# A change to a kernel

A Trainium2 kernel in raw Bass. Each change is traced through the code before it is run; then its result is given, and at the end why.

## The inputs

From the reference program:

~~~python
kernel_name = 'mk_decoder_postln_d1_seqx_r4_f1f54d'
~~~

The reference program's inputs, by name, type and shape:

~~~text
x: float32 [2, 512, 1024]
ctx_4096: float32 [2, 1024, 1024]
L0_attn_qkv_w: float32 [12288, 1024]
L0_attn_out_w: float32 [1024, 4096]
L0_attn_gate_w: float32 [4096, 1024]
L0_attn_norm_w: float32 [4096]
L0_xattn_x1_scale: float32 [1]
L0_xattn_x1_zp: float32 [1]
L0_xattn_x2_scale: float32 [1]
L0_xattn_x2_zp: float32 [1]
L0_ffn_up: float32 [16, 64, 256]
L0_ffn_down: float32 [16, 256, 64]
L0_ffn_perm: int32 [1024]
~~~

## The kernel

This version passes the check below. Parts that the changes do not touch are left out, as marked.

~~~python
import concourse.bass as bass
from concourse import mybir
from contextlib import ExitStack
F32 = mybir.dt.float32
F16 = mybir.dt.float16
BF16 = mybir.dt.bfloat16
I32 = mybir.dt.int32
ALU = mybir.AluOpType
ACT = mybir.ActivationFunctionType
P = 128
B, S, D = 2, 512, 1024
KT = D // P
ST = S // P
H, HD = 32, 128
GH = 2
NG = H // GH
HT = S // 2
CTX = 1024
FH, FD, FM = 16, 64, 256
FP = FH * FD // P
HALF = 512
W_SCALE = 64.0
G_SCALE = 1.0 / 16.0
EPS = 1e-5
Q_MAX = 255.0
Q_MID = 128.0
ROUND = 1.5 * 2.0 ** 23
LAYER_IDX, N_LAYERS = 1, 32
NSTAGE = 5
NH = 8
POOL_SUMS = (0, 2, 4)
QT = KT // 2
BLK = QT * P
PRODUCTS = {1: (0, 0, 0), 2: (1, 1, 0), 3: (6, 3, 1), 4: (3, 6, 2), 5: (2, 2, 1), 6: (4, 4, 1), 7: (5, 5, 2)}
UNITS = (0, 1, 2, 3)
LAST_UNITS = (0, 2, 1, 3)
AHEAD = 2
LAG = 3
BEHIND = 3
STAGGER = (1, 1)
SCORE_GROUPS = ((0,), (1, 3), (2,))
S_OFF = {0: 0, 1: S, 3: 2 * S - P, 2: 2 * S}
N_SCORES = sum(S - P * j for j in range(ST))
SEMAPHORES = (
    ["const_in", "ones_set", "quant_set", "x_hi", "x_lo", "w_hi", "w_lo", "sig", "silu", "qkv_hi", "qkv_lo",
     "gate_sig", "score_mm", "decayed", "s_hi", "s_lo", "attend_mm", "sq", "gated", "g_hi", "g_lo", "ssq", "out_mm",
     "acc", "ctx_scaled", "ctx_clamped", "row_mm", "row", "norm_mm", "norm_var", "norm_eps", "norm_rstd",
     "resid", "stats", "aggr", "var_eps", "rstd", "shift", "normed", "q1_scaled", "q1_clamped", "q1_n", "q1_tmm",
     "q1_t", "rsum_mm", "rsum", "rowed", "x_mm", "x_acc", "t_mm", "t_copy", "ffn_in", "up_mm", "gelu", "down_mm", "y", "sum_act", "sum1", "sq_pool", "sum2", "sq_last", "total_mm", "mean", "mean2", "var", "var_c",
     "inv", "rs", "y_sub", "y_pool", "y_mul", "stored", "bits_set", "x_t1", "x_t3", "x_t2", "x_t4", "pair_sum",
     "prod_mm", "seeded", "p7_copied", "u3", "c22", "v_mm", "v_copied", "v_sub", "v_turned"]
    + ["stashed", "stash_out"] + [f"ctx_in{b}" for b in range(B)] + [f"pair_in{i}" for i in range(2)] + [f"xm_in{i}" for i in range(4)]
    + [f"raw_in{i}" for i in range(NSTAGE)] + [f"raw_out{i}" for i in range(NSTAGE)]
    + [f"decay_in{i}" for i in range(2)]
    + [f"gathered{b}_{p}" for b in range(B) for p in range(FP)]
)
HELD = ("held", 0)
class Ring:
    def __init__(self, slots, free_at):
        self.slots, self.free_at, self.at = list(slots), free_at, 0
    def take(self):
        assert any(self.free_at[slot] is not HELD for slot in self.slots)
        while self.free_at[self.slots[self.at]] is HELD:
            self.at = (self.at + 1) % len(self.slots)
        slot, self.at = self.slots[self.at], (self.at + 1) % len(self.slots)
        token, self.free_at[slot] = self.free_at[slot], HELD
        return slot, slot, token
    def give(self, slot, token):
        self.free_at[slot] = token
    def join(self, other):
        self.slots += other.slots
class Plan:
    def __init__(self):
        self.steps, self.value = [], {}
        self.bank_free = [None] * 8
        self.ring, self.main_ring, self.aring = (Ring(r, self.bank_free) for r in (range(3), range(3, 7), range(7, 8)))
# ... lines 77 to 80 left out
        self.vo_free, self.vo_ready, self.late_ready = None, [], None
        self.ffn_w = None
        self.t_mm, self.t_seeded, self.t_p7, self.t_u3, self.t_c22, self.s7_free = {}, None, None, None, None, None
        self.qk_done, self.qk_free = {}, None
        self.gate_done, self.gate_free = {}, [None] * GH
        self.sig_at, self.sig_free = 0, [None, None]
        self.decay_ready, self.decay_free = {}, [None, None]
        self.v_done, self.v_hl_free = [None, None], [None, None]
        self.v_units_free = None
        self.s_ready, self.s_free = None, None
        self.g_done, self.g_free = {}, [None, None]
        self.ssq_done, self.acc_done = ("ones_set", 1), {}
        self.ctx_done, self.stash = [None, None], None
        self.row_done, self.row_free = [None, None], None
        self.q1n_free, self.q1t_free = {}, {}
# ... lines 96 to 101 left out
    def tick(self, name, by=1):
        self.value[name] = self.value.get(name, 0) + by
        return name, self.value[name]
    def add(self, kind, **fields):
        fields["kind"] = kind
        self.steps.append(fields)
        return fields
    def load(self, b, s):
        i, slot, free = self.raw.take()
        self.add("load", b=b, s=s, slot=slot, free=free)
        return i, self.tick(f"raw_in{slot}", 16)
    def load_ffn_weights(self, free):
        for name in ("up", "down"):
            self.add("ffn_load", name=name, free=free)
            self.ffn_w = self.tick("ffn_in", 16)
    def stash_scale(self):
        item = self.stash = self.unsplit.pop(0)
        self.add("stash_scale", slot=item["slot"], landed=item["landed"])
        item["scaled"] = self.tick("ctx_scaled")
    def stash_round(self):
        item = self.stash
        _, b, i = item["what"]
        clamped = self.tick("ctx_clamped")
        self.add("stash_round", b=b, i=i, slot=item["slot"], scaled=item["scaled"], clamped=clamped,
                 done=self.tick("stashed"))
        self.pair_slot_free[item["slot"]] = self.tick("stash_out", 16)
    def load_ctx(self, b, free):
        for i in range(2):
            self.add("ctx_load", b=b, i=i, free=free[i], stashed=("stash_out", self.value["stash_out"]))
            self.ctx_done[b] = self.tick(f"ctx_in{b}", 16)
    def load_pair(self, what):
        slot = self.loads % 2
        self.loads += 1
        self.add("pair_load", what=what, slot=slot, free=self.pair_slot_free[slot])
        landed = self.tick(f"pair_in{slot}", 16)
        self.unsplit.append(dict(what=what, slot=slot, landed=landed))
# ... lines 138 to 148 left out
        lo = self.tick("w_lo")
# ... lines 150 to 154 left out
            self.pairs_split += 1
            self.unsplit.pop(0)
    def split_vo(self, part):
        item = self.unsplit[0]
        late = item["what"] == ("o", NG - 1)
        self.add("vo_split", part=part, slot=item["slot"], ready=item["landed"], late=late,
                 free=self.t_mm[6] if late else self.vo_free, hi=self.tick("w_hi"))
        lo = self.tick("w_lo")
        if late:
            self.late_ready = lo
        else:
            self.vo_ready = [lo] if part == 0 else [self.vo_ready[0], lo]
        if part == 1:
            self.pair_slot_free[item["slot"]] = lo
            self.unsplit.pop(0)
    def product(self, i):
        wp = self.pairs % 2
        block, x, bank = PRODUCTS[i]
        free = {1: self.bank_free[0], 7: self.bank_free[2], 2: self.t_seeded, 6: self.t_seeded, 5: self.t_u3,
                4: self.t_u3, 3: self.t_c22}[i]
# ... lines 175 to 177 left out
        mm = self.t_mm[i] = self.tick("prod_mm")
# ... lines 179 to 182 left out
    def seed(self):
        self.add("seed", mm=self.t_mm[1], free=self.bank_free[1])
        self.t_seeded = self.tick("seeded")
    def copy_p7(self):
        self.add("copy_p7", mm=self.t_mm[7], free=self.s7_free)
        self.t_p7 = self.tick("p7_copied")
    def add_u3(self):
        self.add("u3", mm=self.t_mm[6], p7=self.t_p7)
        self.t_u3 = self.tick("u3")
    def add_c22(self):
        self.add("c22", mm=self.t_mm[5])
        self.t_c22 = self.tick("c22")
    def result(self, r):
        place, sign = ((0, 1.0), (1, 1.0), (2, -1.0), (None, -1.0))[r]
        return self.t_c22 if r == 3 else self.t_mm[(2, 3, 4)[r]], place, sign
    def release(self, place, token):
        if place is None:
            self.s7_free = token
        else:
            self.bank_free[place] = token
    def gate_out(self, r):
        done, place, sign = self.result(r)
        self.add("gate_out", r=r, done=done, place=place, sign=sign, free=self.gate_free[r // 2])
        self.gate_done[r // 2] = self.tick("gate_sig")
        self.release(place, self.gate_done[r // 2])
    def silu(self, done, place, sign, dst, dst_free):
        gi = self.sig_at % 2
        self.sig_at += 1
        st = self.add("silu", done=done, place=place, sign=sign, gi=gi, sig_free=self.sig_free[gi], sig=self.tick("sig"),
                      silu=self.tick("silu"), dst=dst, free=dst_free, hi=self.tick("qkv_hi"))
        self.sig_free[gi] = st["silu"]
        return self.tick("qkv_lo")
    def qk_out(self, which, r):
        done, place, sign = self.result(r)
        lo = self.silu(done, place, sign, (which, r), self.qk_free)
        self.release(place, lo)
        self.qk_done[(which, r // 2)] = lo
    def v_out(self, r):
        done, place, sign = self.result(r)
        lo = self.silu(done, place, sign, ("v_unit", r), self.v_units_free)
        self.release(place, lo)
        self.add("v_turn", r=r, ready=lo, free=max(self.v_hl_free))
        self.v_done = [self.tick("v_turned", 16)] * B
        self.vo_free = self.v_done[0]
    def begin_v(self, b):
        (_, bank0, free0), (_, bank1, free1) = self.main_ring.take(), self.main_ring.take()
        return dict(b=b, banks=(bank0, bank1), free=(free0, free1), mm=[None, None])
    def part_v(self, v, part):
        b, half, x = v["b"], part % 2, (0, 2, 1, 3)[part]
        met = x in self.x_block_met
        self.x_block_met.add(x)
        before = (v["free"][0], v["free"][1], v.get("copied"), v.get("sub"))[part]
        mm = self.tick("v_mm")
        self.add("v_part", part=part, b=b, bank=v["banks"][half], block=x, before=before, w=self.vo_ready[part // 2],
                 x=None if met else self.x_block[x])
        if part == 0:
            v["gi"] = self.sig_at % 2
            self.sig_at += 1
            self.add("v_copy", bank=v["banks"][0], mm=mm, gi=v["gi"], free=self.sig_free[v["gi"]])
            v["copied"] = self.tick("v_copied")
        elif part == 1:
            self.add("v_sub", bank=v["banks"][1], mm=mm, gi=v["gi"], copied=v["copied"])
            v["sub"] = self.sig_free[v["gi"]] = self.tick("v_sub")
        else:
            v["mm"][half] = self.vo_free = mm
    def end_v(self, v, half):
        bank = v["banks"][half]
        self.v_done[v["b"]] = self.silu(v["mm"][half], bank, 1.0, ("v", v["b"], half), self.v_hl_free[v["b"]])
        self.main_ring.give(bank, self.v_done[v["b"]])
    def values(self, b):
        v = self.begin_v(b)
        self.part_v(v, 0)
        self.part_v(v, 1)
        self.part_v(v, 2)
        self.end_v(v, 0)
        self.part_v(v, 3)
        self.end_v(v, 1)
    def scores(self, n, unit):
        h, b = n * GH + unit // 2, unit % 2
        st = self.add("scores", h=h, b=b, qk=max(self.qk_done[("q", unit // 2)], self.qk_done[("k", unit // 2)]),
                      s_free=self.s_free, decay=self.decay_ready[h % 2], parts=[])
        for _ in SCORE_GROUPS:
            i, bank, free = self.main_ring.take()
            part = dict(bank=bank, free=free, mm=self.tick("score_mm"), decayed=self.tick("decayed"),
                        hi=self.tick("s_hi"))
            self.s_ready = self.tick("s_lo")
            self.main_ring.give(bank, self.s_ready)
            st["parts"].append(part)
        self.qk_free = part["mm"]
        self.decay_free[h % 2] = part["decayed"]
    def attend(self, n, unit):
        h, b = n * GH + unit // 2, unit % 2
        i, bank, free = self.aring.take()
        gi = self.sig_at % 2
        self.sig_at += 1
        st = self.add("attend", h=h, b=b, bank=bank, free=free, s=self.s_ready, v=self.v_done[b], gi=gi,
                      mm=self.tick("attend_mm"), sq_free=self.sig_free[gi], sq=self.tick("sq"),
                      gate=self.gate_done[h % GH], gated=self.tick("gated"), g_free=self.g_free[b],
                      hi=self.tick("g_hi"), ssq_before=self.ssq_done)
        self.s_free = st["mm"]
        self.v_hl_free[b] = st["mm"]
        self.gate_free[h % GH] = st["gated"]
        self.g_done[(h % GH, b)] = self.tick("g_lo")
        self.aring.give(bank, self.g_done[(h % GH, b)])
        self.ssq_done = self.sig_free[gi] = self.tick("ssq")
    def out(self, n, b, s, half):
        i, bank, free = self.main_ring.take()
        st = self.add("out", n=n, b=b, s=s, half=half, bank=bank, free=free, w=self.vo_ready[1] if n < NG - 1 else self.late_ready,
                      gated=max(self.g_done[(i, b)] for i in range(GH)), mm=self.tick("out_mm"),
                      before=self.acc_done.get((b, s, half)))
        self.acc_done[(b, s, half)] = self.tick("acc")
        self.main_ring.give(bank, self.acc_done[(b, s, half)])
        self.g_free[b] = st["mm"]
        if n < NG - 1:
            self.vo_free = self.v_units_free = st["mm"]
    def load_decay(self, h):
        slot = h % 2
        self.add("decay", h=h, free=self.decay_free[slot])
        self.decay_ready[slot] = self.tick(f"decay_in{slot}", 16)
    def x_split(self, block):
        self.add("x_split", block=block, hi=self.tick("x_hi"))
        self.x_block[block] = self.tick("x_lo")
    def context_row(self, b):
        st = self.add("context_row", b=b, ready=self.ctx_done[b], row_free=self.row_free, parts=[])
        for _ in range(2):
            i, bank, free = self.ring.take()
            part = dict(bank=bank, free=free, mm=self.tick("row_mm"))
            self.row_done[b] = self.tick("row")
            self.ring.give(i, self.row_done[b])
            st["parts"].append(part)
    def norm(self, s, b, ready):
        self.add("stats", b=b, s=s, ready=ready, stats=self.tick("stats"), aggr=self.tick("aggr"),
                 eps=self.tick("var_eps"), rstd=self.tick("rstd"))
        yield None
        st = self.add("normalise", b=b, s=s, rstd=("rstd", self.steps_rstd(b, s)), shift=self.tick("shift"))
        yield self.tick("normed")
    def steps_rstd(self, b, s):
        return next(st["rstd"][1] for st in reversed(self.steps) if st["kind"] == "stats" and (st["b"], st["s"]) == (b, s))
    def rows_tile(self, b, s):
        i, bank, free = self.ring.take()
        st = self.add("row_scale", b=b, s=s, bank=bank, free=free, ssq=self.ssq_done, mm=self.tick("norm_mm"),
                      var=self.tick("norm_var"))
# ... lines 325 to 328 left out
        st = self.add("residual", b=b, s=s, slot=j, rs=rs, landed=landed, acc=self.acc_done[(b, s, 1)])
        done = self.tick("resid")
# ... lines 331 to 333 left out
        j, slot, free = self.raw.take()
        st = self.add("quantise", b=b, s=s, slot=slot, free=free, x=x1, scaled=self.tick("q1_scaled"),
                      clamped=self.tick("q1_clamped"), dst_free=self.q1n_free[(b, s % 2)])
# ... lines 337 to 339 left out
        i, bank, free = self.ring.take()
        st = self.add("q1_transpose", b=b, s=s, bank=bank, free=free, q1n=q1n, mm=self.tick("q1_tmm"),
                      dst_free=self.q1t_free[(b, s % 2)])
# ... lines 343 to 348 left out
        i, bank, free = self.ring.take()
        st = self.add("row_sum", b=b, s=s, bank=bank, free=free, q1t=q1t, ctx=self.ctx_done[b],
                      mm=self.tick("rsum_mm"), rsum=self.tick("rsum"), row=self.row_done[b])
        self.ring.give(i, st["rsum"])
        rowed = self.tick("rowed")
        st = self.add("ctx_product", b=b, s=s, rowed=rowed, parts=[])
        for _ in range(2):
# ... lines 356 to 363 left out
        j, slot, free = self.raw.take()
        st = self.add("x2_store", b=b, s=s, slot=slot, free=free, x2=x2, parts=[])
        for _ in range(2):
# ... lines 367 to 391 left out
        to_sum, to_total, totals, done = [], [], [], []
# ... lines 393 to 439 left out
        def total():
            if not to_total:
                return
            i, p, y, sq = to_total.pop(0)
            first, last = not totals, p == FP - 1
            if first:
                totals.extend(self.ring.take() for _ in range(2))
            self.add("total", b=b, p=p, i=i, y=y, sq=sq, first=first, last=last, banks=[t[1] for t in totals],
                     free=[t[2] for t in totals] if first else [None, None], sums=list(self.sum_free[b]))
            done[:] = self.tick("total_mm"), self.tick("total_mm")
            self.sq_last_free[i] = done[1]
# ... lines 451 to 462 left out
        st = self.add("last_stats", b=b, banks=[t[1] for t in totals], sum1=done[0], sum2=done[1],
                      mean=self.tick("mean"), mean2=self.tick("mean2"), var=self.tick("var"), var_c=self.tick("var_c"),
                      inv=self.tick("inv"))
# ... lines 466 to 476 left out
                self.tick("stored", 16)
            yield
def main_part(plan):
    items = [("v", 0), ("gate", 0), ("q", 0), ("k", 0)]
    for n in range(1, NG - 1):
        items += [("gate", n), ("q", n), ("o", n - 1)]
        if n <= B * KT // 2:
            items += [("ctx", (n - 1) // QT, (n - 1) % QT)]
        items += [("k", n), ("vt", n)]
    n = NG - 1
    items += [("gate", n), ("q", n), ("v", n), ("k", n), ("o", n - 1), ("o", n)]
    items.reverse()
    def load_next():
        if items:
            plan.load_pair(items.pop())
    def split_pair(part):
        if plan.unsplit and plan.unsplit[0]["what"][0] in ("gate", "q", "k", "vt"):
            plan.split_pair(part)
            if part == 2:
                load_next()
    def split_vo():
        plan.split_vo(0)
        plan.split_vo(1)
        load_next()
    def stash_round():
        plan.stash_round()
        load_next()
    def x_load(block):
        plan.add("x_load", block=block)
        plan.tick(f"xm_in{block}", 16)
    def x_sum(name):
        plan.add(name)
        plan.tick(name)
# ... lines 510 to 547 left out
    plan.x_split(6)
    def product_pair(kind, n, slots):
        def out(r):
            if kind == "v":
                plan.v_out(r)
            elif kind != "gate":
                plan.qk_out(kind, r)
        def fill(place):
            for f in slots.get(place, ()):
                f()
        fill("start")
        plan.product(1)
        plan.seed()
        fill("p1")
        plan.product(7)
        plan.copy_p7()
        fill("p7")
        plan.product(2)
        out(0)
        fill("p2")
        plan.product(6)
        plan.add_u3()
        fill("p6")
        plan.product(5)
        plan.add_c22()
        out(3)
        fill("p5")
        plan.product(4)
        out(2)
        fill("p4")
        plan.product(3)
        out(1)
        fill("p3")
    for n in range(NG):
        first, last, stash = n == 0, n == NG - 1, 0 < n <= B * KT // 2
        def score(i):
            return lambda: plan.scores(n - 1, UNITS[i])
        def attend(i):
            return lambda: plan.attend(n - 1, UNITS[i])
        def out(*js):
            return [lambda j=j: plan.out(n - 1, j // 8, j // 2 % 4, j % 2) for j in js]
        def part(i):
            return lambda: split_pair(i)
        def value(b):
            return lambda: plan.values(b)
        def gate(r):
            return lambda: plan.gate_out(r)
        product_pair("gate", n, {
# ... lines 596 to 600 left out
        } if first else {
            "start": [score(0)],
            "p1": [part(0)],
            "p7": [attend(0), score(1)],
            "p2": [part(1)],
            "p6": [attend(1), score(2), gate(0)],
            "p5": [part(2)],
            "p4": [attend(2), score(3)],
            "p3": [gate(1), split_vo] + ([plan.stash_scale] if stash else []),
        })
        gate_rest = [gate(3), gate(2)]
        product_pair("q", n, {"p1": gate_rest, "p7": [part(0)], "p6": [part(1)], "p4": [part(2)]} if first else {
            "p1": [attend(3)] + gate_rest + [value(0)],
            "p7": [part(0)],
            "p6": [part(1)],
            "p4": [part(2)],
            "p3": [value(1)],
        } if last else {
            "p1": [attend(3)] + out(0, 1) + gate_rest + ([stash_round] if stash else []),
            "p7": [part(0)],
            "p6": out(2, 3) + [part(1)],
            "p5": out(4, 5),
            "p4": [part(2)] + out(6, 7),
            "p3": out(8, 9, 10, 11, 12, 13, 14, 15),
        })
        if not first:
            plan.load_decay(n * GH)
            plan.load_decay(n * GH + 1)
        product_pair("k", n, {
            "p1": [split_vo],
            "p6": out(0, 1),
        } if last else {"p2": [part(0)], "p5": [part(1)], "p3": [part(2)]})
        if not (first or last):
            product_pair("v", n, {"p2": [part(0)], "p5": [part(1)], "p3": [part(2)]})
def final_part(plan):
    n = NG - 1
    products_over = plan.t_mm[3]
    for slot in range(NSTAGE):
        plan.raw.free_at[slot] = plan.tmp_free if slot == 4 else plan.pair_slot_free[slot // 2]
    late = plan.unsplit[0]["slot"]
    def out(n, *js):
        for j in js:
            plan.out(n, j // 8, j // 2 % 4, j % 2)
    def run(*phases, until):
        done = set()
        while not until(done):
            for phase, steps in phases:
                for _ in range(steps):
                    if phase not in done and not until(done):
                        try:
                            next(phase)
                        except StopIteration:
                            done.add(phase)
    def some(phase, steps):
        for _ in range(steps):
            next(phase, None)
# ... lines 657 to 659 left out
        plan.raw.free_at[slot] = plan.pair_slot_free[late]
# ... lines 661 to 677 left out
    plan.row_free = plan.qk_free
    plan.q1t_free = {(b, i): plan.qk_free for b in range(B) for i in range(2)}
    plan.q1n_free = {(b, i): max(plan.gate_free) for b in range(B) for i in range(2)}
# ... lines 681 to 685 left out
    plan.sum_free[0] = list(plan.sig_free)
    plan.sq_last_free[:] = plan.decay_free
    plan.sqf_free = plan.s7_free
# ... lines 689 to 692 left out
    for _ in range(FP):
# ... lines 694 to 696 left out
    plan.sum_free[1] = [plan.q1n_free[(0, 0)], plan.q1n_free[(0, 1)]]
# ... lines 698 to 702 left out
def make_plan():
    plan = Plan()
    main_part(plan)
    final_part(plan)
    return plan
class Chip:
    def __init__(self, nc, stack, dram):
        def sb(name, shape, dt):
            return stack.enter_context(nc.sbuf_tensor(name, shape, dt))
        self.dram = dram
        self.sem = {n: stack.enter_context(nc.semaphore(n)) for n in SEMAPHORES}
# ... lines 714 to 718 left out
        self.vo = sb("w_vo", [P, 2, 2 * D], F16)
# ... lines 720 to 723 left out
        self.s_hl = sb("scores_split", [P, 2, N_SCORES], F16)
# ... lines 725 to 756 left out
        self.q1_t = [[k_flat[:, i * D:(i + 1) * D].bitcast(BF16).rearrange("p (k s) -> p k s", k=KT)
                      for i in (2 * b, 2 * b + 1)] for b in range(B)]
        self.q1_n = [[self.gates[:, b, i].bitcast(BF16) for i in range(2)] for b in range(B)]
        self.sums = ([t[:, :] for t in self.sig32], [self.gates[:, 0, i] for i in range(2)])
        v_flat = self.v_hl[:, :, :, :, :, :, :].rearrange("p h n b i g d -> p (h n b i g d)")
        self.hid = [v_flat[:, i * 2 * S:(i + 1) * 2 * S].bitcast(F32) for i in range(4)]
        self.v_units = self.vo[:, :, :].rearrange("p n m -> p (n m)")
        self.hid += [self.g_hl[b][:, i].rearrange("p n s -> p (n s)").bitcast(F32) for b in range(B) for i in range(GH)]
        self.banks = [stack.enter_context(nc.psum_tensor(f"bank{i}", [P, HALF], F32)) for i in range(8)]
        self.s1, self.z1, self.s2, self.z2 = (self.quant_sb[:, i:i + 1] for i in range(4))
        (self.inv1, self.inv2, self.c1, self.c2, self.s12, self.c1s, self.c2s,
         self.kc) = (self.qc[:, i:i + 1] for i in range(8))
    def pair_source(self, what):
# ... lines 770 to 782 left out
    def pair_blocks(self, part, slot, wp):
        blocks = (slice(0, 2), slice(2, 4), slice(4, 7))[part]
        src = self.sums_pair[:, :] if part == 2 else self.raw_pair[:, slot, blocks]
        return src.rearrange("p c m -> p (c m)"), [self.wp[:, wp, n, blocks].rearrange("p c m -> p (c m)")
                                                    for n in range(2)]
    def stash_of(self, slot):
        raw = self.raw_pair[:, slot].rearrange("p c m -> p (c m)").rearrange("p (k d) -> p k d", k=2)
        return raw, raw.bitcast(BF16)[:, :, 0:D]
    def vo_part(self, part, slot, late):
        src = self.raw_pair[:, slot, 2 * part:2 * part + 2].rearrange("p c m -> p (c m)")
        dst = self.vo_late if late else self.vo
        return src, [dst[:, n, part * D:(part + 1) * D] for n in range(2)]
    def x_source(self, block):
        first, last = slice(0, QT), slice(QT, KT)
        return {0: (self.x2p[0][:, first, :], 1.0, "xm_in0", 16), 1: (self.x2p[0][:, last, :], 1.0, "xm_in3", 16),
                2: (self.t1_32, 1.0, "x_t1", 1), 3: (self.x2p[1][:, last, :], 1.0, "xm_in2", 16),
                4: (self.t2_32, -1.0, "x_t2", 1), 5: (self.x2p[1][:, first, :], 1.0, "x_t3", 1),
                6: (self.x2p[0][:, last, :], 1.0, "x_t4", 1)}[block]
    def placed(self, place):
        return self.s7[:, :] if place is None else self.banks[place][:, :]
    def split_target(self, dst):
        if dst[0] == "v":
            return [self.v_hl[:, dst[2], n, dst[1]].rearrange("p i g d -> p (i g d)") for n in range(2)]
        if dst[0] == "v_unit":
            return [self.v_units[:, (2 * dst[1] + n) * S:(2 * dst[1] + n + 1) * S] for n in range(2)]
        name, r = dst
        return [self.units[name][:, r // 2, n, :, r % 2 * HT:(r % 2 + 1) * HT] for n in range(2)]
    def gate_at(self, st):
        return self.gates[:, st["h"] % GH, st["b"]]
    def small_of(self, st):
        return self.small[:, st["b"] * ST + st["s"]]
    def stats_of(self, st):
        return self.stats[:, st["b"] * ST + st["s"]]
def like(ap, dst):
    return ap if len(dst.shape) == 2 else ap.rearrange("p (b s) -> p b s", b=B)
def until(engine, sem, token):
    if token is not None:
        engine.wait_ge(sem[token[0]], token[1])
def sync_program(sp, c, plan):
    sem = c.sem
    for st in plan.steps:
        kind = st["kind"]
        if kind == "load":
            until(sp, sem, st["free"])
            sp.dma_start(c.raw[st["slot"]][:, :], c.dram["x_n"][st["b"], st["s"]]).then_inc(sem[f"raw_in{st['slot']}"], 16)
        elif kind == "ffn_load":
            until(sp, sem, st["free"])
# ... lines 830 to 832 left out
            until(sp, sem, st["free"])
            sp.dma_start(c.decay_sb[slot][:, :], c.dram["decay"][st["h"]]).then_inc(sem[f"decay_in{slot}"], 16)
        elif kind == "pair_load":
            slot = st["slot"]
            until(sp, sem, st["free"])
            sp.dma_start(c.raw_pair[:, slot].rearrange("p (h c) m -> p h (c m)", h=GH),
                         c.pair_source(st["what"])).then_inc(sem[f"pair_in{slot}"], 16)
        elif kind == "v_turn":
            r = st["r"]
            sp.wait_ge(sem["qkv_lo"], st["ready"][1])
            until(sp, sem, st["free"])
            sp.dma_start(c.v_hl[:, r % 2, :, :, :, 1 - r // 2].rearrange("p n b i d -> p (n b i) d"),
                         c.v_units[:, 2 * r * S:2 * (r + 1) * S], transpose=True).then_inc(sem["v_turned"], 16)
        elif kind == "stash_round":
            sp.wait_ge(sem["stashed"], st["done"][1])
            sp.dma_start(c.dram["ctx16"][st["b"]][:, st["i"] * 2 * D:(st["i"] + 1) * 2 * D].rearrange("p (k d) -> p k d", k=2),
                         c.stash_of(st["slot"])[1]).then_inc(sem["stash_out"], 16)
        elif kind == "ctx_load":
            b, i = st["b"], st["i"]
            until(sp, sem, st["free"])
            sp.wait_ge(sem["stash_out"], st["stashed"][1])
            sp.dma_start(c.ctx_block[b][i], c.dram["ctx16"][b][:, i * 4 * D:(i + 1) * 4 * D]
                         ).then_inc(sem[f"ctx_in{b}"], 16)
        elif kind == "x_load":
            b, half = ((0, 0), (1, 0), (1, 1), (0, 1))[st["block"]]
            ks = slice(half * QT, (half + 1) * QT)
            sp.dma_start(c.x2p[b][:, ks, :], c.dram["x_t"][:, ks, b * S:(b + 1) * S]
                         ).then_inc(sem[f"xm_in{st['block']}"], 16)
def three(pe, out, pairs):
    n = 3 * len(pairs)
    m = 0
    for (a_hi, a_lo), (b_hi, b_lo) in pairs:
        for a, b in ((a_hi, b_hi), (a_hi, b_lo), (a_lo, b_hi)):
            m += 1
            last = pe.matmul(out, a, b, start=m == 1, stop=m == n)
    return last
def tensor_program(pe, c, plan):
    sem = c.sem
    for st in plan.steps:
        kind = st["kind"]
        b = st.get("b")
        if kind == "dummy":
            pe.wait_ge(sem["ones_set"], 1)
            pe.matmul(c.banks[1][:, :], c.ones16[:, :], c.ssq[:, 0, :].bitcast(BF16)[:, 0:S], start=True,
                      stop=True).then_inc(sem["bits_set"])
        elif kind == "product":
            i, wp = st["i"], st["wp"]
            block, x, place = PRODUCTS[i]
            bank, fresh = c.banks[place], i in (1, 7)
            until(pe, sem, st["free"])
            until(pe, sem, st["x"])
            pe.wait_ge(sem["w_lo"], st["w"][1])
            for k in range(QT):
# ... lines 886 to 889 left out
                mm = pe.matmul(bank[:, :], w_lo, x_hi, start=False, stop=k == QT - 1, skip_group_check=not fresh)
            mm.then_inc(sem["prod_mm"])
        elif kind == "v_part":
            part = st["part"]
            bank, first, ks = c.banks[st["bank"]], part < 2, part // 2 * QT
            w = c.vo[:, :, :].rearrange("p n (k m) -> p n k m", k=KT)
            until(pe, sem, st["before"])
            until(pe, sem, st["x"])
            pe.wait_ge(sem["w_lo"], st["w"][1])
            for i in range(2):
                cols, out = slice((2 * b + i) * P, (2 * b + i + 1) * P), bank[:, i * GH * HD:(i + 1) * GH * HD]
                plain = first and i == 0
                for k in range(QT):
# ... lines 903 to 906 left out
                    mm = pe.matmul(out, x_lo, w_hi, start=False, stop=k == QT - 1, skip_group_check=True)
            mm.then_inc(sem["v_mm"])
        elif kind == "scores":
            q, k = (c.units[name][:, st["h"] % GH, :, b] for name in ("q", "k"))
            pe.wait_ge(sem["qkv_lo"], st["qk"][1])
            for group, part in zip(SCORE_GROUPS, st["parts"]):
                until(pe, sem, part["free"])
# ... lines 914 to 917 left out
                    width += n
                mm.then_inc(sem["score_mm"])
        elif kind == "attend":
            bank = c.banks[st["bank"]]
            until(pe, sem, st["free"])
            pe.wait_ge(sem["s_lo"], st["s"][1])
            until(pe, sem, st["v"])
            for j in range(ST):
                at = slice(S_OFF[j], S_OFF[j] + S - P * j)
                vh, vl = (c.v_hl[:, j // 2, n, b, j % 2, st["h"] % GH] for n in range(2))
                sh, sl = c.s_hl[:, 0, at], c.s_hl[:, 1, at]
                pe.matmul(bank[:, j * P:S], vh, sh, start=j == 0, stop=False)
                pe.matmul(bank[:, j * P:S], vh, sl, start=False, stop=False)
                mm = pe.matmul(bank[:, j * P:S], vl, sh, start=False, stop=j == ST - 1)
            mm.then_inc(sem["attend_mm"])
        elif kind == "out":
            cols, outs = slice(st["s"] * P, (st["s"] + 1) * P), st["half"] * HALF
            w = c.vo if st["n"] < NG - 1 else c.vo_late
            until(pe, sem, st["free"])
            pe.wait_ge(sem["w_lo"], st["w"][1])
            pe.wait_ge(sem["g_lo"], st["gated"][1])
            three(pe, c.banks[st["bank"]][:, :],
                  [((c.g_hl[b][:, i, 0, cols], c.g_hl[b][:, i, 1, cols]),
                    [w[:, n, i * D + outs:i * D + outs + HALF] for n in range(2)])
                   for i in range(GH)]).then_inc(sem["out_mm"])
        elif kind == "context_row":
            pe.wait_ge(sem["quant_set"], 1)
            pe.wait_ge(sem[f"ctx_in{b}"], st["ready"][1])
            for half, part in enumerate(st["parts"]):
                bank, outs = c.banks[part["bank"]], slice(half * HALF, (half + 1) * HALF)
                until(pe, sem, part["free"])
# ... lines 949 to 951 left out
        elif kind == "row_scale":
            cols = slice(st["s"] * P, (st["s"] + 1) * P)
            until(pe, sem, st["free"])
            pe.wait_ge(sem["ssq"], st["ssq"][1])
            pe.matmul(c.banks[st["bank"]][:, 0:1], c.ssq[:, b, cols], c.ones32[:, 0:1], start=True,
                      stop=True).then_inc(sem["norm_mm"])
        elif kind == "q1_transpose":
            ps, src = c.banks[st["bank"]][:, :].bitcast(BF16), c.q1_n[b][st["s"] % 2]
            until(pe, sem, st["free"])
# ... lines 961 to 965 left out
        elif kind == "row_sum":
            bank, qt = c.banks[st["bank"]], c.q1_t[b][st["s"] % 2]
            until(pe, sem, st["free"])
            pe.wait_ge(sem["q1_t"], st["q1t"][1])
            pe.wait_ge(sem[f"ctx_in{b}"], st["ctx"][1])
            for k in range(KT):
                mm = pe.matmul(bank[:, 0:1], qt[:, k, :], c.ones16[:, 0:1], start=k == 0, stop=k == KT - 1)
# ... lines 973 to 977 left out
                until(pe, sem, part["free"])
# ... lines 979 to 981 left out
        elif kind == "x2_store":
            x = c.acc[b][:, st["s"], :]
            pe.wait_ge(sem["normed"], st["x2"][1])
            for half, part in enumerate(st["parts"]):
                bank = c.banks[part["bank"]]
                until(pe, sem, part["free"])
                for k in range(4):
                    cols = slice((half * 4 + k) * P, (half * 4 + k + 1) * P)
                    mm = pe.transpose(bank[:, k * P:(k + 1) * P], x[:, cols], c.ident32[:, :])
                mm.then_inc(sem["t_mm"])
        elif kind == "up":
            pe.wait_ge(sem[st["x"][0]], st["x"][1])
            pe.wait_ge(sem["ffn_in"], st["w"][1])
            for a in range(2):
                rows, at = slice(a * FD, (a + 1) * FD), st["p"] * FM + st["mc"] * P
                until(pe, sem, st["free"][a])
                pe.matmul(c.banks[st["banks"][a]][:, :], c.up_sb[rows, at:at + P], c.x2p[b][rows, st["p"], :], start=True,
                          stop=True).then_inc(sem["up_mm"])
        elif kind == "down":
            p, mc, bank = st["p"], st["mc"], c.banks[st["bank"]]
            until(pe, sem, st["free"])
# ... lines 1003 to 1007 left out
        elif kind == "total":
            y, sq, first = c.x2p[b][:, st["p"], :], c.decay_sb[st["i"]][:, :], st["first"]
            tot1, tot2 = (c.banks[i][:, :] for i in st["banks"])
            until(pe, sem, st["free"][0])
            until(pe, sem, st["free"][1])
# ... lines 1013 to 1017 left out
            pe.wait_ge(sem["y"], st["y"][1])
            pe.matmul(tot1, c.ones32[:, :], y, start=first and not st["last"], stop=st["last"]).then_inc(sem["total_mm"])
            pe.wait_ge(sem["sq_last"], st["sq"][1])
            pe.matmul(tot2, c.ones32[:, :], sq, start=first and not st["last"], stop=st["last"]).then_inc(sem["total_mm"])
def scalar_program(act, c, plan):
    sem, d = c.sem, c.dram
    for dst, src in ((c.nw_sb, "norm_w"), (c.ident32, "ident"), (c.perm_sb, "perm"),
                     (c.quant_sb, "quant")):
        act.dma_start(dst[:, :], d[src]).then_inc(sem["const_in"], 16)
    for st in plan.steps:
        kind = st["kind"]
        b = st.get("b")
        if kind == "pair_split":
            src, (hi, _) = c.pair_blocks(st["part"], st["slot"], st["wp"])
            until(act, sem, st["free"])
            act.wait_ge(sem[st["ready"][0]], st["ready"][1])
            act.activation(hi, src, ACT.Copy, scale=W_SCALE).then_inc(sem["w_hi"])
        elif kind == "vo_split":
            src, (hi, _) = c.vo_part(st["part"], st["slot"], st["late"])
            until(act, sem, st["free"])
            act.wait_ge(sem[st["ready"][0]], st["ready"][1])
            act.activation(hi, src, ACT.Copy, scale=W_SCALE).then_inc(sem["w_hi"])
        elif kind == "x_split":
            src, sign, name, value = c.x_source(st["block"])
            src = src.rearrange("p k s -> p (k s)") if len(src.shape) == 3 else src
            act.wait_ge(sem[name], value)
            act.activation(c.xb[:, st["block"], 0].rearrange("p k s -> p (k s)"), src, ACT.Copy,
                           scale=sign).then_inc(sem["x_hi"])
        elif kind == "seed":
            act.wait_ge(sem["prod_mm"], st["mm"][1])
            until(act, sem, st["free"])
            act.activation(c.banks[1][:, :], c.banks[0][:, :], ACT.Copy).then_inc(sem["seeded"])
        elif kind == "copy_p7":
            act.wait_ge(sem["prod_mm"], st["mm"][1])
            until(act, sem, st["free"])
            act.activation(c.s7[:, :], c.banks[2][:, :], ACT.Copy).then_inc(sem["p7_copied"])
        elif kind == "gate_out":
            r = st["r"]
            act.wait_ge(sem[st["done"][0]], st["done"][1])
            until(act, sem, st["free"])
            dst = c.gates[:, r // 2, :, r % 2 * HT:(r % 2 + 1) * HT]
            act.activation(dst, like(c.placed(st["place"]), dst), ACT.Sigmoid,
                           scale=st["sign"] / W_SCALE).then_inc(sem["gate_sig"])
        elif kind == "v_copy":
            act.wait_ge(sem["v_mm"], st["mm"][1])
            until(act, sem, st["free"])
            act.activation(c.sig32[st["gi"]][:, :], c.banks[st["bank"]][:, :], ACT.Copy).then_inc(sem["v_copied"])
        elif kind == "silu":
            src, dst = c.placed(st["place"]), c.split_target(st["dst"])[0]
            act.wait_ge(sem[st["done"][0]], st["done"][1])
            until(act, sem, st["sig_free"])
            act.activation(c.sig32[st["gi"]][:, :], src, ACT.Sigmoid, scale=st["sign"] / W_SCALE).then_inc(sem["sig"])
            act.wait_ge(sem["silu"], st["silu"][1])
            until(act, sem, st["free"])
            act.activation(dst, like(src, dst), ACT.Copy).then_inc(sem["qkv_hi"])
        elif kind == "scores":
            for group, part in zip(SCORE_GROUPS, st["parts"]):
                width, at = sum(S - P * j for j in group), S_OFF[group[0]]
                act.wait_ge(sem["decayed"], part["decayed"][1])
                until(act, sem, st["s_free"])
                act.activation(c.s_hl[:, 0, at:at + width], c.banks[part["bank"]][:, 0:width], ACT.Copy,
                               scale=1.0).then_inc(sem["s_hi"])
        elif kind == "attend":
            bank = c.banks[st["bank"]]
            act.wait_ge(sem["attend_mm"], st["mm"][1])
            until(act, sem, st["sq_free"])
            act.activation(c.sig32[st["gi"]][:, :], bank[:, :], ACT.Square).then_inc(sem["sq"])
            act.wait_ge(sem["gated"], st["gated"][1])
            until(act, sem, st["g_free"])
            act.activation(c.g_hl[b][:, st["h"] % GH, 0], bank[:, :], ACT.Copy, scale=G_SCALE).then_inc(sem["g_hi"])
        elif kind == "stash_scale":
            src, _ = c.stash_of(st["slot"])
# ... lines 1090 to 1099 left out
            until(act, sem, st["free"])
# ... lines 1101 to 1106 left out
                           c.banks[st["bank"]][:, :].bitcast(BF16), ACT.Copy).then_inc(sem["q1_t"])
# ... lines 1108 to 1145 left out
    def split_low(src, scale, hi, lo):
        return dve.scalar_tensor_tensor(out=lo, in0=src, scalar=scale, in1=hi, op0=ALU.mult, op1=ALU.subtract)
# ... lines 1148 to 1405 left out
def decoder_program(nc, dram):
    plan = make_plan()
    with ExitStack() as stack:
        c = Chip(nc, stack, dram)
        sync_program(nc.sync, c, plan)
        tensor_program(nc.tensor, c, plan)
        scalar_program(nc.scalar, c, plan)
        vector_program(nc.vector, c, plan)
        gpsimd_program(nc.gpsimd, c, plan)
def kernel(x, ctx_4096, L0_attn_qkv_w, L0_attn_out_w, L0_attn_gate_w, L0_attn_norm_w, L0_xattn_x1_scale,
# ... lines 1416 to 1419 left out
    def rows(a):
        return np.ascontiguousarray(a)
# ... lines 1422 to 1446 left out
    dram = {n: nc.dram_tensor(n, a.shape, mybir.dt.from_np(a.dtype), kind="ExternalInput").ap() for n, a in data.items()}
    dram["out"] = [nc.dram_tensor(f"out_t{b}", (D, S), F32, kind="ExternalOutput").ap() for b in range(B)]
    dram["ctx16"] = [nc.dram_tensor(f"ctx16_{b}", (P, KT * D), BF16, kind="Internal").ap() for b in range(B)]
    dram["scratch"] = [nc.dram_tensor(f"x2_t{b}", (D, S), F32, kind="Internal").ap() for b in range(B)]
# ... lines 1451 to 1454 left out
~~~

## The check

Each version is built for the chip and then run in the instruction-level simulator with its race detector on. The run must end, and the outputs must be finite and agree with the reference within bounds. A version can fail by a data race, a semaphore race, a deadlock, NaN or inf, wrong values, a read of memory that it has not written, or a refusal by the build. The simulator fills memory that was never written with NaN and refuses most reads of bytes that still belong to an earlier tile.

## Change 1, to the kernel above

~~~diff
--- before.py
+++ after.py
@@ -86,7 +86,6 @@
         self.sig_at, self.sig_free = 0, [None, None]
         self.decay_ready, self.decay_free = {}, [None, None]
         self.v_done, self.v_hl_free = [None, None], [None, None]
-        self.v_units_free = None
         self.s_ready, self.s_free = None, None
         self.g_done, self.g_free = {}, [None, None]
         self.ssq_done, self.acc_done = ("ones_set", 1), {}
@@ -219,11 +218,14 @@
         self.qk_done[(which, r // 2)] = lo
     def v_out(self, r):
         done, place, sign = self.result(r)
-        lo = self.silu(done, place, sign, ("v_unit", r), self.v_units_free)
+        lo = self.silu(done, place, sign, ("v_unit", r), self.s_free if r == 0 else self.vo_free)
         self.release(place, lo)
         self.add("v_turn", r=r, ready=lo, free=max(self.v_hl_free))
         self.v_done = [self.tick("v_turned", 16)] * B
-        self.vo_free = self.v_done[0]
+        if r == 0:
+            self.s_free = self.v_done[0]
+        if r == 1:
+            self.vo_free = self.v_done[0]
     def begin_v(self, b):
         (_, bank0, free0), (_, bank1, free1) = self.main_ring.take(), self.main_ring.take()
         return dict(b=b, banks=(bank0, bank1), free=(free0, free1), mm=[None, None])
@@ -294,7 +296,7 @@
         self.main_ring.give(bank, self.acc_done[(b, s, half)])
         self.g_free[b] = st["mm"]
         if n < NG - 1:
-            self.vo_free = self.v_units_free = st["mm"]
+            self.vo_free = st["mm"]
     def load_decay(self, h):
         slot = h % 2
         self.add("decay", h=h, free=self.decay_free[slot])
@@ -480,9 +482,10 @@
     items = [("v", 0), ("gate", 0), ("q", 0), ("k", 0)]
     for n in range(1, NG - 1):
         items += [("gate", n), ("q", n), ("o", n - 1)]
+        items += [("k", n)]
         if n <= B * KT // 2:
             items += [("ctx", (n - 1) // QT, (n - 1) % QT)]
-        items += [("k", n), ("vt", n)]
+        items += [("vt", n)]
     n = NG - 1
     items += [("gate", n), ("q", n), ("v", n), ("k", n), ("o", n - 1), ("o", n)]
     items.reverse()
@@ -498,7 +501,8 @@
         plan.split_vo(0)
         plan.split_vo(1)
         load_next()
-    def stash_round():
+    def stash():
+        plan.stash_scale()
         plan.stash_round()
         load_next()
     def x_load(block):
@@ -579,7 +583,7 @@
         out(1)
         fill("p3")
     for n in range(NG):
-        first, last, stash = n == 0, n == NG - 1, 0 < n <= B * KT // 2
+        first, last, stashing = n == 0, n == NG - 1, 0 < n <= B * KT // 2
         def score(i):
             return lambda: plan.scores(n - 1, UNITS[i])
         def attend(i):
@@ -606,7 +610,7 @@
             "p6": [attend(1), score(2), gate(0)],
             "p5": [part(2)],
             "p4": [attend(2), score(3)],
-            "p3": [gate(1), split_vo] + ([plan.stash_scale] if stash else []),
+            "p3": [gate(1), split_vo],
         })
         gate_rest = [gate(3), gate(2)]
         product_pair("q", n, {"p1": gate_rest, "p7": [part(0)], "p6": [part(1)], "p4": [part(2)]} if first else {
@@ -616,22 +620,33 @@
             "p4": [part(2)],
             "p3": [value(1)],
         } if last else {
-            "p1": [attend(3)] + out(0, 1) + gate_rest + ([stash_round] if stash else []),
+            "p1": [attend(3)] + out(0, 1) + gate_rest,
             "p7": [part(0)],
             "p6": out(2, 3) + [part(1)],
             "p5": out(4, 5),
-            "p4": [part(2)] + out(6, 7),
-            "p3": out(8, 9, 10, 11, 12, 13, 14, 15),
+            "p4": [part(2)],
         })
         if not first:
             plan.load_decay(n * GH)
             plan.load_decay(n * GH + 1)
-        product_pair("k", n, {
+        product_pair("k", n, {"p2": [part(0)], "p5": [part(1)], "p3": [part(2)]} if first else {
             "p1": [split_vo],
             "p6": out(0, 1),
-        } if last else {"p2": [part(0)], "p5": [part(1)], "p3": [part(2)]})
+        } if last else {
+            "p1": out(6, 7) + ([stash] if stashing else []),
+            "p2": [part(0)],
+            "p6": out(8, 9),
+            "p5": [part(1)] + out(10, 11),
+            "p3": [part(2)],
+        })
         if not (first or last):
-            product_pair("v", n, {"p2": [part(0)], "p5": [part(1)], "p3": [part(2)]})
+            product_pair("v", n, {
+                "p1": out(12, 13),
+                "p2": [part(0)],
+                "p6": out(14, 15),
+                "p5": [part(1)],
+                "p3": [part(2)],
+            })
 def final_part(plan):
     n = NG - 1
     products_over = plan.t_mm[3]
@@ -760,7 +775,9 @@
         self.sums = ([t[:, :] for t in self.sig32], [self.gates[:, 0, i] for i in range(2)])
         v_flat = self.v_hl[:, :, :, :, :, :, :].rearrange("p h n b i g d -> p (h n b i g d)")
         self.hid = [v_flat[:, i * 2 * S:(i + 1) * 2 * S].bitcast(F32) for i in range(4)]
-        self.v_units = self.vo[:, :, :].rearrange("p n m -> p (n m)")
+        vo_flat = self.vo[:, :, :].rearrange("p n m -> p (n m)")
+        self.v_units = [self.s_hl[:, :, :].rearrange("p n s -> p (n s)")[:, 0:2 * S]]
+        self.v_units += [vo_flat[:, i * 2 * S:(i + 1) * 2 * S] for i in range(3)]
         self.hid += [self.g_hl[b][:, i].rearrange("p n s -> p (n s)").bitcast(F32) for b in range(B) for i in range(GH)]
         self.banks = [stack.enter_context(nc.psum_tensor(f"bank{i}", [P, HALF], F32)) for i in range(8)]
         self.s1, self.z1, self.s2, self.z2 = (self.quant_sb[:, i:i + 1] for i in range(4))
@@ -804,7 +821,7 @@
         if dst[0] == "v":
             return [self.v_hl[:, dst[2], n, dst[1]].rearrange("p i g d -> p (i g d)") for n in range(2)]
         if dst[0] == "v_unit":
-            return [self.v_units[:, (2 * dst[1] + n) * S:(2 * dst[1] + n + 1) * S] for n in range(2)]
+            return [self.v_units[dst[1]][:, n * S:(n + 1) * S] for n in range(2)]
         name, r = dst
         return [self.units[name][:, r // 2, n, :, r % 2 * HT:(r % 2 + 1) * HT] for n in range(2)]
     def gate_at(self, st):
@@ -842,7 +859,7 @@
             sp.wait_ge(sem["qkv_lo"], st["ready"][1])
             until(sp, sem, st["free"])
             sp.dma_start(c.v_hl[:, r % 2, :, :, :, 1 - r // 2].rearrange("p n b i d -> p (n b i) d"),
-                         c.v_units[:, 2 * r * S:2 * (r + 1) * S], transpose=True).then_inc(sem["v_turned"], 16)
+                         c.v_units[r], transpose=True).then_inc(sem["v_turned"], 16)
         elif kind == "stash_round":
             sp.wait_ge(sem["stashed"], st["done"][1])
             sp.dma_start(c.dram["ctx16"][st["b"]][:, st["i"] * 2 * D:(st["i"] + 1) * 2 * D].rearrange("p (k d) -> p k d", k=2),
~~~

### Trace

1. The hunks, in order.
   - `__init__`: drops `v_units_free`.
   - `v_out`: the silu guard becomes `self.s_free if r == 0 else self.vo_free`. After the turn, r=0 sets `s_free`, and r=1 sets `vo_free`, both to a `v_turned` token.
   - `out`: sets only `vo_free`.
   - `items`: the k pair moves before the ctx pair.
   - `stash`: scale, round and load become one function; the loop flag is renamed `stashing`.
   - Slots: the stash moves from gate p3/q p1 to k p1. Outs 6-15 move from the q product to k (6-11) and v (12-15).
   - `Chip`: `v_units[0]` becomes the first 2*S of flattened `s_hl`; units 1-3 take `vo` elements 0-3071.
   - `split_target` and `v_turn` index that list.

2. Shapes. `N_SCORES` is 512+384+256+128 = 1280, so `s_hl` has 2560 fp16 elements per partition and `[:, 0:2 * S]` is 0-1023, all in the hi half. `vo` has 2*2048 = 4096 elements and three units use 3072. Each unit is [128, 1024], as `c.v_units[:, 2 * r * S:2 * (r + 1) * S]` was. The lo write `n * S:(n + 1) * S` stays inside it. The transpose source is still SBUF, 2-byte, 128 partitions, and issued from SP, with the same destination. No bytes are added. This closes.

3. Pair order. Do the splits meet the right item? For n=1 the queue is gate, q, o0, k, ctx, vt, then gate 2. The gate product splits q1 at p1, p2 and p5; p3 runs `split_vo` on o0. The q product splits k1 at p7, p6 and p4. In the k product, p1 runs `stash`, which pops ctx, and p2, p5, p3 split vt. The v product splits gate 2. Every pop matches. For n=9 `B * KT // 2` = 8 makes `stashing` false and no ctx item exists, so k is followed by vt. For n=15 the last branch is unchanged: v pair split between k and o, as the item list has it. Each popped pair is followed by one `load_next`, and `stash_round` sets `pair_slot_free` before that load. The FIFO keeps slots alternating. This closes.

4. Do the outs still cover all sixteen parts? q: 0-5; k: 6-11; v: 12-15. Each appears once, for n from 1 to 14. `out` takes and gives main-ring banks 3-6, while products use 0-2, so no bank is shared with a product. The g_hl overwrite in the next attend is guarded by `g_free`, the latest `out_mm`. The k-product `split_vo` runs only when last, so no weight split overwrites `vo` under a late out. This closes.

5. Is `vo` still read when a unit lands there? `product_pair` calls results in order r = 0, 3, 2, 1. In v product n, p1 emits outs 12, 13; product 2 then gives r=0, which goes to `s_hl`; p6 emits outs 14, 15; only then do product 5 and r=3 come. The guard for r=3 is `self.vo_free`, the mm of out 15. r=2 and r=1 use the same token, because `vo_free` is replaced only after r=1's turn. The ACT hi write waits for that matmul, after all reads of `vo`. The lo write is in the omitted part of the vector program; its call and ticks in `silu` are unchanged. The printed hi write closes for `vo`.

6. Does r=0 overwrite scores still being read? `s_free` at that point is the mm of attend(3), run in q p1. `act.activation(dst, ...)` for silu hi follows `until(act, sem, st["free"])`, so the last attend matmul has completed. This direction closes.

7. The opposite direction: the turn of r=0 reads `s_hl` by DMA, and the next writer is `scores(n, UNITS[0])` at "start" of gate n+1. Its ACT line `until(act, sem, st["s_free"])` now waits on `v_turned`. Each v product ticks it four times by 16. For n=1 the tokens are r=0: 16, r=3: 32, r=2: 48, r=1: 64. `s_free` is ("v_turned", 16). For n=2 it is 80 out of 80, 96, 112, 128; for n=14 it is 848 out of 848 to 896.

8. Can `v_turned >= 16` be met by anything other than r=0's DMA? SP issues r=0 after `sp.wait_ge(sem["qkv_lo"], ...)` and `until(sp, sem, st["free"])`, the latter an attend token. For r=3 it waits on the later `qkv_lo` and the same attend token. Neither waits on `v_turned`. Pair loads emitted between them wait on slot tokens such as `w_lo`, not on the turn. So up to four transposes, all incrementing `v_turned`, can be in flight at once.

9. Does the SP queue order them? The Trainium skill's DMA page says completion is not FIFO per issuing engine, that a DMA's engines finish independently, and that two DMAs in flight sharing a semaphore can satisfy an intermediate wait before the first has fully landed. Increments from r=3 can supply part of the 16 while r=0 is still reading. They share one SP transpose stream, which avoids the cross-stream corruption hazard, but does not order completion.

10. Does another wait before the scores writes repair this? ACT has waited for `decayed`, which follows the score matmuls and `qkv_lo` of q and k; those say nothing of the turn. PE's full wait on the last value (64) is in `attend`, which follows the scores writes. ACT's full wait through `vo_free` is in `vo_split` at gate p3, also later. The group writes `c.s_hl[:, 0, at:at + width]` start with at 0, width 512, then at 512, width 512: exactly the 1024 elements that r=0's DMA reads. No printed line closes it.

11. Was this wait form present before? Formerly `v_done` and `vo_free` were consumed only after r=1, at 64, 128 and so on, when every issued increment was required and the total was unambiguous. The silu guard was an `out_mm` token. The intermediate value is a new kind of wait. Semaphores for reusable slots are separate (`raw_in{i}`, `pair_in{i}`, `decay_in{i}`), and `ctx_in` is consumed at its final total, so none of those printed waits has this form.

12. Deadlock check: scores waits on r=0's turn, whose inputs are silu r=0 and old attends. Both precede scores in plan order, so no cycle appears. `vo_split` waits for the full turn total, also issued earlier. `stash_scale` then `stash_round` sit next to each other, with the ctx load issued back at the o split, so its landing needs nothing later. This closes.

13. Weighing. Buffers, item order and out placement hold. The fault is the wait at 16 (then 80, 144, ...) on `v_turned` while the DMAs for r=3, 2 and 1 may add to the same semaphore. It is first met when gate 2 starts. The data overlap in `s_hl` is a consequence of the same ambiguous wait; in ordinary timing r=0 has probably finished, so values may come out right. The forecast is a semaphore race, the doubt being whether the detector treats one queue's DMAs as ordered.

Verdict before the run: it fails with a semaphore race (chance of passing: 24 in 100).

### Result

The version failed with a semaphore race.

~~~text
SemaphoreRace: Activation (I-12511) waits for semaphore $186 v_turned >= 16, which can be met by SP (I-85) (incremented it to 16) and also by SP (I-94) (incremented it to 64): on hardware the wait may pass after either.
~~~

## Trying a fix

Steps 7 to 9 found it: `Activation (I-12511)` holds the r=0 token 16; `SP (I-85)` reaches 16 and `SP (I-94)` 64, the totals of the first and fourth turns. `s_free` must take the r=1 token, as `vo_free` does; no new semaphore is needed.

~~~diff
--- before.py
+++ after.py
@@ -223,8 +223,6 @@
         self.add("v_turn", r=r, ready=lo, free=max(self.v_hl_free))
         self.v_done = [self.tick("v_turned", 16)] * B
-        if r == 0:
-            self.s_free = self.v_done[0]
         if r == 1:
-            self.vo_free = self.v_done[0]
+            self.s_free = self.vo_free = self.v_done[0]
     def begin_v(self, b):
         (_, bank0, free0), (_, bank1, free1) = self.main_ring.take(), self.main_ring.take()
~~~

The scores writes now wait for 64, 128 and so on, which needs all four turns; the next product's turns follow through `qkv_hi` and `qkv_lo`, after the wait. The r=0 silu guard still sees the attend token. The r=1 turn needs only its silu and old attends, so no cycle appears, and no bytes are added. The remaining doubt is a second fault in the moved stash or in the left-out vector lines. Chance of passing: 88 in 100.

The patched version passed the check.

The pass confirms that waiting for each product's complete total removes the race. The patched version was not run on a chip. The patch cures the fault and keeps the unit buffers, item order and out placement. It orders more than the data needs: the next gate's first scores copies wait for turns r=3, 2 and 1 too, although only r=0 reads `s_hl`. The "must" in the try is too strong: a semaphore of r=0's own, with `attend` waiting on both, would also do. That later turns follow through `qkv_lo` rests on left-out vector lines, but printed lines order them as well: each later turn waits for an `attend_mm` token, and that attend on PE has already waited for the earlier product's full `v_turned` total.

## Why change 1 failed

The deciding rule is in the message and on the Trainium skill's DMA page: when in-flight DMAs share a semaphore, later ones' engine increments can fill an earlier count.

By that rule a chip is exposed too: Activation may write `s_hl` elements 0 to 1023 while r=0's transpose still reads them (not run). The earlier kernel waited only for each product's completed total and guarded its units with an `out_mm` token.

The trace in hindsight. Steps 7 to 10 decided it: the intermediate token, the unordered turns on SP, the shared-semaphore rule and the overlap in `s_hl`.

Step 3 is false in "v pair split between k and o". The last items run gate, q, v, k, o, o, and v is split at gate p3, before k. Step 8 is false in "Pair loads emitted between them": in the v product `load_next` runs only with `part(2)` at p3, after r=1's turn, so no pair load stands between the turns. Its conclusion is unaffected.

Step 5 left the lo write in the omitted vector program. The patched version keeps the item order, out placement and unit buffers, so its pass bears out steps 4, 5 and 12, and the rest of step 3, for the check. The trace named no independent second fault; the early overwrite in step 13 follows from the same wait and is gone in the patched version.

To carry over. When a change starts consuming an intermediate value of a semaphore that several DMAs increment, check that the later DMAs are issued only after that wait has passed, or only after the DMAs that it counts have completed. If neither holds, wait for the total of all the DMAs that may be in flight, or give each its own semaphore and make every consumer of the old total wait on each one it needs.
